# Sharing the evacuation of the attention output bank between the Scalar and Vector engines

A Trainium2 kernel in raw Bass, reviewed for correctness before it was run.

## The reference

~~~python
import numpy as np
import jax
import jax.numpy as jnp
def _softmax(x, axis=-1):
    return jax.nn.softmax(x, axis=axis)
def _gelu(x):
    return jax.nn.gelu(x, approximate=True)
def _silu(x):
    return jax.nn.silu(x)
def _sigmoid(x):
    return jax.nn.sigmoid(x)
def _layernorm(x, axis=-1, eps=1e-05):
    m = jnp.mean(x, axis=axis, keepdims=True)
    v = jnp.var(x, axis=axis, keepdims=True)
    return (x - m) / jnp.sqrt(v + eps)
def _scatter_add(tgt, idx, src, axis=0):
    return tgt.at[idx].add(src)
def _segment_sum(src, seg, n):
    return jax.ops.segment_sum(src, seg, n)
kernel_name = 'mk_seq_preln_d1_jaxref_r4_7b5705'
def setup_inputs(seed: int=0):
    np.random.seed(seed)
    _w = jnp.asarray
    def _L0_attn_setup():
        import jax, jax.numpy as jnp
        import numpy as np
        D_MODEL = 512
        N_HEADS = 32
        N_KV_HEADS = 8
        D_K = D_MODEL // N_HEADS
        REPS = N_HEADS // N_KV_HEADS
        B, S = (2, 512)
        key = jax.random.key(seed)
        ks = jax.random.split(key, 6)
        sd = 1.0 / np.sqrt(D_MODEL)
        return {'x': jax.random.normal(ks[0], (B, S, D_MODEL), jnp.float32), 'Wq': jax.random.normal(ks[1], (D_MODEL, N_HEADS * D_K), jnp.float32) * sd, 'bq': jnp.zeros((N_HEADS * D_K,), jnp.float32), 'Wk': jax.random.normal(ks[2], (D_MODEL, N_KV_HEADS * D_K), jnp.float32) * sd, 'bk': jnp.zeros((N_KV_HEADS * D_K,), jnp.float32), 'Wv': jax.random.normal(ks[3], (D_MODEL, N_KV_HEADS * D_K), jnp.float32) * sd, 'bv': jnp.zeros((N_KV_HEADS * D_K,), jnp.float32), 'Wo': jax.random.normal(ks[4], (N_HEADS * D_K, D_MODEL), jnp.float32) * sd, 'bo': jnp.zeros((D_MODEL,), jnp.float32)}
    _L0_attn_in = _L0_attn_setup()
    def _L0_ffn_setup():
        import jax, jax.numpy as jnp
        import numpy as np
        NUM_EXPERTS_PER_TOK = 2
        key = jax.random.key(seed)
        k1, k2, k3, k4 = jax.random.split(key, 4)
        B, S, D, O, E = (4, 512, 512, 512, 8)
        x = jax.random.normal(k1, (B, S, D), dtype=jnp.float32)
        gate_w = jax.random.normal(k2, (E, D), dtype=jnp.float32) * (1.0 / np.sqrt(D))
        expert_w = jax.random.normal(k3, (E, O, D), dtype=jnp.float32) * (1.0 / np.sqrt(D))
        expert_b = jax.random.normal(k4, (E, O), dtype=jnp.float32) * 0.01
        return {'x': x, 'gate_w': gate_w, 'expert_w': expert_w, 'expert_b': expert_b}
    _L0_ffn_in = _L0_ffn_setup()
    _d = {'L0_attn_x': _L0_attn_in['x'], 'L0_attn_Wq': _L0_attn_in['Wq'], 'L0_attn_bq': _L0_attn_in['bq'], 'L0_attn_Wk': _L0_attn_in['Wk'], 'L0_attn_bk': _L0_attn_in['bk'], 'L0_attn_Wv': _L0_attn_in['Wv'], 'L0_attn_bv': _L0_attn_in['bv'], 'L0_attn_Wo': _L0_attn_in['Wo'], 'L0_attn_bo': _L0_attn_in['bo'], 'L0_ffn_gate_w': _L0_ffn_in['gate_w'], 'L0_ffn_expert_w': _L0_ffn_in['expert_w'], 'L0_ffn_expert_b': _L0_ffn_in['expert_b']}
    _x0 = _d['L0_attn_x']
    _d['L0_attn_x'] = jax.random.normal(jax.random.fold_in(jax.random.key(seed), 1), (1, 2048, 512), dtype=_x0.dtype)
    del _x0
    return _d
def reference(L0_attn_x, L0_attn_Wq, L0_attn_bq, L0_attn_Wk, L0_attn_bk, L0_attn_Wv, L0_attn_bv, L0_attn_Wo, L0_attn_bo, L0_ffn_gate_w, L0_ffn_expert_w, L0_ffn_expert_b):
    def _L0_attn_ref(x, Wq, bq, Wk, bk, Wv, bv, Wo, bo):
        import jax, jax.numpy as jnp
        import numpy as np
        D_MODEL = 512
        N_HEADS = 32
        N_KV_HEADS = 8
        D_K = D_MODEL // N_HEADS
        REPS = N_HEADS // N_KV_HEADS
        B, S = (2, 512)
        b, s, _ = x.shape
        Q = (x @ Wq + bq).reshape(b, s, N_HEADS, D_K).transpose(0, 2, 1, 3)
        K = (x @ Wk + bk).reshape(b, s, N_KV_HEADS, D_K).transpose(0, 2, 1, 3)
        V = (x @ Wv + bv).reshape(b, s, N_KV_HEADS, D_K).transpose(0, 2, 1, 3)
        K = jnp.repeat(K, REPS, axis=1)
        V = jnp.repeat(V, REPS, axis=1)
        scores = jnp.einsum('bhqd,bhkd->bhqk', Q, K) / jnp.sqrt(jnp.float32(D_K))
        attn = jax.nn.softmax(scores, axis=-1)
        out = jnp.einsum('bhqk,bhkd->bhqd', attn, V)
        out = out.transpose(0, 2, 1, 3).reshape(b, s, N_HEADS * D_K)
        return out @ Wo + bo
    def _L0_ffn_ref(x, gate_w, expert_w, expert_b):
        import jax, jax.numpy as jnp
        import numpy as np
        NUM_EXPERTS_PER_TOK = 2
        B, S, D = x.shape
        xf = x.reshape(B * S, D)
        gate_logits = xf @ gate_w.T
        top_vals, top_idx = jax.lax.top_k(gate_logits, NUM_EXPERTS_PER_TOK)
        w = jax.nn.softmax(top_vals.astype(jnp.float32), axis=-1).astype(x.dtype)
        y_all = jnp.einsum('td,eod->teo', xf, expert_w) + expert_b[None, :, :]
        y_sel = jnp.take_along_axis(y_all, top_idx[:, :, None], axis=1)
        out = jnp.sum(y_sel * w[:, :, None], axis=1)
        return out.reshape(B, S, -1)
    x = L0_attn_x
    x = x + _L0_attn_ref(_layernorm(x, axis=-1), L0_attn_Wq, L0_attn_bq, L0_attn_Wk, L0_attn_bk, L0_attn_Wv, L0_attn_bv, L0_attn_Wo, L0_attn_bo)
    x = x + _L0_ffn_ref(_layernorm(x, axis=-1), L0_ffn_gate_w, L0_ffn_expert_w, L0_ffn_expert_b)
    return x
_drawn_inputs = setup_inputs
def setup_inputs(seed=0):
    import zlib
    import numpy as np
    out = dict(_drawn_inputs(seed))
    spreads = {'L0_attn_bq': (0.0, 0.312),
     'L0_attn_bk': (0.0, 0.8),
     'L0_attn_bv': (0.0, 0.1),
     'L0_attn_bo': (0.0, 0.1)}
    factors = {'L0_ffn_expert_b': 8.0}
    for name, (base, spread) in spreads.items():
        noise = np.random.default_rng([zlib.crc32(name.encode()), seed]).standard_normal(out[name].shape)
        drawn = base * np.exp(spread * noise) if base else spread * noise
        out[name] = jnp.asarray(drawn.astype(out[name].dtype))
    for name, factor in factors.items():
        out[name] = (out[name] * factor).astype(out[name].dtype)
    return out
~~~

## The kernel before

This version passed the check below.

Parts that the change does not touch are left out, as marked.

~~~python
from contextlib import ExitStack
import concourse.bass as bass
from concourse import mybir
ALU = mybir.AluOpType
ACT = mybir.ActivationFunctionType
AX = mybir.AxisListType
F32 = mybir.dt.float32
BF16 = mybir.dt.bfloat16
U32 = mybir.dt.uint32
F32R = mybir.dt.float32r
P = 128
EPS = 1e-5
def preln_attention_moe(nc, x, Wq, bq, Wk, bk, Wv, bv, Wo, bo, gate_w, expert_w, expert_b, out):
    _, T, D = x.shape
    E = gate_w.shape[1]
    KVD = Wk.shape[1]
    DK = 16
    G = KVD // DK
    REP = D // KVD
    KD = D // P
    CH = 512
    NC = T // CH
    TT = CH // P
    NKT = T // P
    NKC = T // CH
    N = G * NC
    SCALE = DK ** -0.5
    CROW = 3 * DK
    ROWS = CROW + 2
    HALVES = (0, 64)
    NQD = NKD = 3 * len(HALVES)
    PROJ = [(0, 0)] + [(0, u) for u in range(1, 5)] + [(c, 0) for c in range(1, NC)]
    EARLY = len(PROJ)
    PROJ += [(c, u) for c in range(1, NC) for u in (1, 2, 4, 3)]
    LAST = len(PROJ) - 1
    PROJ_BANK = [u if p < EARLY else [0, 1, 6, 7][u - 1] for p, (c, u) in enumerate(PROJ)]
    SLOTS = 4
    KSLOTS = 4
    BEHIND = 2
    SPLIT, TURN = 9, 11
    PRING = 16
    UNITS = NKT * REP
    SBANKS = [0, 1, 7]
    RING = [("score", u) for u in range(UNITS)]
    MUNITS = REP * TT * NKC // 2
    AHEAD = MUNITS - 2 * SPLIT
    def maximum_of(i, kt):
        return (i + 1, AHEAD + 2 * kt) if kt < SPLIT else (i + 2, 2 * (kt - SPLIT))
    NS = 2 * T // P + E - 1
    SR = 4
    PADS = E - 1
    NX = E * NKT + PADS
    FILL = 5
    TOK, FIRST, DIFF, RSTD, NMR, W = D, D + 1, D + 2, D + 4, D + 5, D + 6
    NO_TOKEN = 4.0 * T - 1.0
    EARLY_C = 2
    S1 = 2 * EARLY_C * TT - E + 1
    COUNTED = tuple(range(EARLY_C - 1, NC))
    GROUPS = NC - EARLY_C + 1
    S2 = S1 + (NS - S1) // 2
    TRING = 8
    S_EARLY = 2 * EARLY_C * TT + E - 1
    S_NEXT = 2 * (NC - 1) * TT + E - 1
    assert (NS - S1) % 2 == 0
    GV = KVD + E
    BLO = 64
    BROWS = BLO + E
    slots_x = nc.dram_tensor("slots_x", [NX * P, W], F32).ap()
    y_rows = nc.dram_tensor("y_rows", [2 * T, D], F32).ap()
    we_his = nc.dram_tensor("we_his", [E, KD, P, D], F32).ap()
    q_parts = nc.dram_tensor("q_parts", [2, D, T], F32).ap()
    k_parts = nc.dram_tensor("k_parts", [2, KVD, T], F32).ap()
    at_parts = nc.dram_tensor("at_parts", [2, D, T], F32).ap()
    sums_rec = nc.dram_tensor("sums_rec", [REP, CH], F32).ap()
# ... lines 75 to 77 left out
    with ExitStack() as ctx:
        def sb(name, shape, dt=F32):
            return ctx.enter_context(nc.sbuf_tensor(name, shape, dt))
        def in_turn(*turns):
            made = []
            for turn in turns:
                with ExitStack() as stack:
                    made.append([stack.enter_context(nc.sbuf_tensor(name, shape, dt)) for name, shape, dt in turn])
            return made
        def sem(name):
            return ctx.enter_context(nc.semaphore(name))
        bank = ctx.enter_context(nc.psum_tensor("bank", [P, 8, CH], F32))
# ... lines 90 to 119 left out
        SH = 2 * REP * TT
        assert SH == 32
        o_acc = sb("o_acc", [P, CH])
        sums = sb("sums", [P, CH // 32])
        rec_b = sb("rec_b", [P, CH])
        quarters = sb("quarters", [P, 32])
        pick = sb("pick", [P, TT, E])
# ... lines 127 to 145 left out
        tok_i = sb("tok_i", [P, TRING, 1], U32)
        (o_hl,), = in_turn([("o_hl", [P, 2, CH], F32R)])
        scratch_sb = sb("scratch", [P, CH])
        be_hl_sb = sb("be_hl", [P, D], F32R)
        scratch, be_hl = scratch_sb[:, :], be_hl_sb[:, :]
# ... lines 151 to 161 left out
        (xT, parts, qf), = in_turn(
            [("xT", [P, NC, KD, CH], F32), ("parts", [P, 5, 2, CH], F32R), ("qf", [P, 5, CH], F32)])
        with nc.sbuf_tensor("we_raw", [P, E, KD, D], F32) as we_raw:
            pass
# ... lines 166 to 171 left out
        (_, x_all), (_, q_st, arena_p, k_st, v_all) = in_turn(
            [("x_gap", [P, NKT * (W - D)], F32),
             ("x_all", [P, NKT, D], F32)],
            [("q_gap", [P, NKT * (W - D)], F32),
             ("q_st", [P, SLOTS, REP, CH], F32R),
             ("arena_p", [P, 8192], F32),
             ("k_st", [P, KSLOTS, T], F32R),
             ("v_all", [P, NKT, KVD], F32)])
        x2_all = sb("x2_all", [P, NKT, W])
        EA = 3
        (_, at_hi2, at_lo2, at_hi0, at_lo0, at_hi1, at_lo1), (we_hi, x2T_hi, x2T_lo), (_, wo_t, _) = in_turn(
            [("we_hi_early", [P, EA, KD, D], F32R), ("at_hi2", [P, KD, CH], F32R), ("at_lo2", [P, KD, CH], F32R),
             ("at_hi0", [P, KD, CH], F32R), ("at_lo0", [P, KD, CH], F32R), ("at_hi1", [P, KD, CH], F32R),
             ("at_lo1", [P, KD, CH], F32R)],
            [("we_hi", [P, E, KD, D], F32R), ("x2T_hi", [P, 2, KD, P], F32R), ("x2T_lo", [P, 2, KD, P], F32R)],
            [("we_hi_seven", [P, E - 1, KD, D], F32R), ("wo_t", [P, KD, D], F32), ("wo_t_end", [P, KD, D], F32)])
        lgT = pad_row[:, 0:CH]
        at_places = ((at_hi0, at_lo0), (at_hi1, at_lo1), (at_hi2, at_lo2))
        AT_PLACE = (0, 1, 2, 1)
# ... lines 191 to 193 left out
        v_flat = v_cur[:, :, :].rearrange("p n e -> p (n e)")
        fin = [(v_flat, pad_row[:, 0:D]), (rec_b[:, :], bo_sb[:, :]), (o_acc[:, :], scratch)]
        fin += [(xs[:, 0, 0:D], xs[:, 1, 0:D]), (xs[:, 2, 0:D], xs[:, 3, 0:D]),
                (ys[:, 0, :], ys[:, 1, :]), (ys[:, 2, :], ys[:, 3, :])]
        FIN = 3
        N_EARLY, N_NEXT = EARLY_C * TT, (NC - 1) * TT
# ... lines 200 to 207 left out
        bv_sb = arena_p[:, 7424:7936].rearrange("p (t n) -> p t n", t=TT)
        probs = arena_p[:, :].rearrange("p (r s) -> p r s", r=PRING)
        x0_dma = [sem(f"x0_dma{t}") for t in range(TT)]
        x_dma = [sem(f"x_dma{c}") for c in range(NC)]
# ... lines 212 to 240 left out
        p_ready = sem("p_ready")
        pv_done = sem("pv_done")
        v_ready = sem("v_ready")
        m_full = sem("m_full")
# ... lines 245 to 251 left out
        shift_dma = sem("shift_dma")
        o_ready = sem("o_ready")
        rec_ready = sem("rec_ready")
        o_dma = sem("o_dma")
# ... lines 256 to 259 left out
        o_hi = sem("o_hi")
        o_lo = sem("o_lo")
        at_dma = [sem(f"at_dma{b}") for b in range(3)]
        xr_dma = sem("xr_dma")
# ... lines 264 to 329 left out
        WO_BANKS, LG_BANK, RK_BANK, XT_BANK = (2, 3, 0, 1), 4, 5, 6
        TURN_WO, WO_GATES = (11, 12), (14, 15)
        LOGITS_AT, BACK_AT, RANKS_AT = {3: 2, 12: 3}, {4: 2, 13: 3}, {7: 2, 15: 3}
        GATES = {3: ("logits", 0), 5: ("back", 0), 7: ("logits", 1), 9: ("ranks", 0), 11: ("back", 1), 14: ("ranks", 1)}
        HEAD, UNROLL = S1 + 1, TRING
        LAPS = (NS - HEAD) // UNROLL
        REST = HEAD + LAPS * UNROLL
# ... lines 337 to 344 left out
        def first_pass(s):
            return isinstance(s, int) and s < SR
        def landed(b, slots):
            return 16 * len(range(b, slots, SR))
# ... lines 349 to 355 left out
        def _(pool):
# ... lines 357 to 405 left out
                pool.tensor_tensor(parts[:, u, 1, :], qf[:, u, :], parts[:, u, 0, :].bitcast(F32),
                                   ALU.subtract).then_inc(parts_ready, 1)
            pool.wait_ge(parts_stored, 16 * len(PROJ))
            pool.dma_start(bo_sb[:, :], bo.partition_broadcast(P)).then_inc(wc_dma, 16)
            pool.wait_ge(proj_full, len(PROJ))
            def load_expert(e):
                pool.dma_start(we_raw[:, bass.ds(e, 1), :, :].squeeze(1),
                               expert_w[bass.ds(e, 1)].squeeze(0).rearrange("(k p) n -> p k n", p=P)).then_inc(wc_dma, 16)
            load_expert(0)
            assert E == G
            pool.wait_ge(pool_step, 15)
            def scatter(n):
                c = n // TT
                if n == 0:
                    pool.wait_ge(fill_dma, 16 * -(-NX // FILL))
                    pool.wait_ge(tok_ready, NC - 1)
                if n % TT == 0:
                    pool.wait_ge(slots_ready, c + 1)
                    if c == NC - 1:
                        pool.wait_ge(tok_ready, NC)
                pool.wait_ge(nmr_ready, n + 1)
                for a in range(2):
                    pool.indirect_dma_start(slots_x, bass.IndirectOffsetOnAxis(ap=slot_i[:, a, n:n + 1], axis=0),
                                            x2_all[:, n, :], None).then_inc(sc_dma[c], 16)
            def shift_parts(j):
                pool.wait_ge(maxq_ready, j + 1)
                pool.tensor_scalar(negated[:, :], max_q[:, :], -1.0, None, ALU.mult).then_inc(neg_step, 1)
                pool.wait_ge(neg_step, 2 + 2 * (j - 1) + 1)
                pool.tensor_copy(parts_q[:, 0, :], negated[:, :]).then_inc(neg_step, 1)
                pool.wait_ge(neg_step, 2 + 2 * (j - 1) + 2)
                pool.tensor_tensor(parts_q[:, 1, :], negated[:, :], parts_q[:, 0, :].bitcast(F32),
                                   ALU.subtract).then_inc(neg_ready, 1)
            def divide_outputs(i):
                g, qc = (i - 1) // NC, (i - 1) % NC
                pool.wait_ge(o_ready, i + 1)
                for h in range(REP):
                    row = 32 * h + DK
                    pool.dma_start(sums[32 * h:32 * h + 32, :], o_acc[row:row + 1, :].rearrange("o (a q) -> o a q", a=32)
                                   ).then_inc(sums_dma, 16)
                pool.wait_ge(rec_ready, i)
                pool.dma_start(sums_rec.rearrange("h (a q) -> (h a) q", a=32), sums[:, :]).then_inc(rec_dma, 16)
                if i == N:
                    scatter(0)
                pool.wait_ge(rec_dma, 16 * i)
                for h in range(REP):
                    pool.dma_start(rec_b[32 * h:32 * h + DK, :], sums_rec[h].partition_broadcast(DK)).then_inc(recb_dma, 16)
                if i == N:
                    scatter(1)
                pool.wait_ge(recb_dma, 16 * REP * i)
                pool.tensor_tensor(o_acc[:, :], o_acc[:, :], rec_b[:, :], ALU.mult).then_inc(o_norm, 1)
                pool.wait_ge(o_norm, i)
                if i > 1:
                    pool.wait_ge(o_dma, 16 * REP * (i - 1))
                    pool.wait_ge(eh_dma, 16 * min(i, E * KD))
                pool.tensor_copy(o_hl[:, 0, :], o_acc[:, :]).then_inc(o_hi, 1)
                pool.wait_ge(o_hi, i)
                pool.tensor_tensor(o_hl[:, 1, :], o_acc[:, :], o_hl[:, 0, :].bitcast(F32), ALU.subtract).then_inc(o_lo, 1)
                if i < N - 1:
                    shift_parts(i + 1)
                pool.wait_ge(o_lo, 2 + i)
                for h in range(REP):
                    row = (g * REP + h) * DK
                    pool.dma_start(at_parts[:, row:row + DK, qc * CH:(qc + 1) * CH].rearrange("a d q -> d a q"),
                                   o_hl[32 * h:32 * h + DK, :, :].bitcast(F32)).then_inc(o_dma, 16)
            def split_weights(q, i):
                e, k, half = q // KD, q % KD, q % 2
                pool.wait_ge(wc_dma, 16 * (1 + e + 1))
                pool.wait_ge(o_dma, 16 * REP * i)
                pool.tensor_copy(o_hl[:, half, :], we_raw[:, e, k, :]).then_inc(eh_ready, 1)
                pool.wait_ge(eh_ready, q + 1)
                pool.tensor_tensor(we_lo[:, e, k, :], we_raw[:, e, k, :], o_hl[:, half, :].bitcast(F32),
                                   ALU.subtract).then_inc(elo_ready, 1)
                pool.dma_start(we_his[e, k], o_hl[:, half, :].bitcast(F32)).then_inc(eh_dma, 16)
            def residual(c):
                pool.wait_ge(s_full, UNITS * (N - NC + c + 1))
# ... lines 481 to 495 left out
            for i in range(1, N):
                if i % NC == 0:
                    pool.wait_ge(pv_done, PRING // REP + NKT * i)
                    place_values(i // NC)
                divide_outputs(i)
# ... lines 501 to 504 left out
                split_weights(i, i)
                if i % KD == KD // 2 and i // KD + 1 < E:
                    load_expert(i // KD + 1)
                if i >= N - NC + 1:
# ... lines 509 to 529 left out
        def _(sp):
# ... lines 531 to 549 left out
            def store_parts(p):
                c, u = PROJ[p]
                sp.wait_ge(parts_ready, p + 1)
                dst = k_parts if u == 0 else q_parts[:, (u - 1) * P:u * P, :]
                sp.dma_start(dst[:, :, c * CH:(c + 1) * CH].rearrange("a p s -> p a s"),
                             parts[:, u, :, :].bitcast(F32)).then_inc(parts_stored, 16)
            def load_keys(g, done):
# ... lines 557 to 560 left out
            def load_queries(j):
                g, qc, slot = j // NC, j % NC, j % SLOTS
                src = [q_parts[a].rearrange("(f d) s -> d f s", d=DK)[:, g * REP:(g + 1) * REP, qc * CH:(qc + 1) * CH]
                       for a in range(2)]
                for r in HALVES:
# ... lines 566 to 576 left out
            def load_attention(c):
# ... lines 578 to 583 left out
                for a in range(2):
                    sp.dma_start(at_hl[c][a][:, :, :].bitcast(F32),
                                 at_parts[a].rearrange("(k p) t -> p k t", p=P)[:, :, c * CH:(c + 1) * CH]).then_inc(at_dma[AT_PLACE[c]], 16)
            for p in range(5):
                store_parts(p)
# ... lines 589 to 602 left out
            for i in range(N):
# ... lines 604 to 608 left out
                if i + SLOTS < N:
                    sp.wait_ge(s_full, UNITS * (i + 1))
                    if i % NC == NC - 1 and i // NC + KSLOTS < G:
                        load_keys(i // NC + KSLOTS, kr_dma)
                        sp.wait_ge(kr_dma, 16 * NKD * (i // NC + KSLOTS))
# ... lines 614 to 616 left out
            def load_slots(s):
                b = ring(s)
                if not first_pass(s):
                    wait_first(xt_full, number(s) - SR + 1)
                    wait_first(meta_read, number(s) - SR + 1)
# ... lines 622 to 627 left out
            def store_tile(n):
                sp.wait_ge(fin_done, n + 1)
                sp.dma_start(out_t[:, n, :], x2_all[:, n, 0:D]).then_inc(out_dma, 16)
            assert E == 8 and EA == 3
            load_attention(0)
            load_attention(1)
            sp.wait_ge(eh_dma, 16 * E * KD)
            sp.wait_ge(pv_done, PRING // REP + NKT * N)
            load_attention(2)
            sp.wait_ge(sums_dma, 16 * REP * N)
# ... lines 638 to 661 left out
            FIRST_BACK = S_EARLY + 4
# ... lines 663 to 687 left out
        def _(act):
# ... lines 689 to 702 left out
            def evacuate_transposes(c):
                for t in range(TT):
                    act.wait_ge(t_full, c * TT + t + 1)
                    act.activation(xT[:, c, :, t * P:(t + 1) * P],
                                   bank[:, 6 + t % 2, :].rearrange("p (k s) -> p k s", k=KD),
                                   ACT.Copy).then_inc(t_evac, 1)
            def evacuate_projection(p):
                u = PROJ[p][1]
                act.wait_ge(proj_full, p + 1)
                bias = bk_sb[:, 0:1] if u == 0 else bq_sb[:, u - 1:u]
                act.activation(qf[:, u, :], bank[:, PROJ_BANK[p], :], ACT.Identity, bias=bias).then_inc(proj_evac, 1)
                act.wait_ge(proj_evac, p + 1)
                act.activation(parts[:, u, 0, :], qf[:, u, :], ACT.Copy).then_inc(hi_ready, 1)
            deviation(0)
            evacuate_transposes(0)
            act.wait_ge(b_dma, 32)
            deviation(1)
            for p in range(5):
                evacuate_projection(p)
            for c in range(1, NC):
                evacuate_transposes(c)
                if c < NC - 1:
                    deviation(c + 1)
                act.wait_ge(parts_stored, 16 * (4 + c))
                evacuate_projection(4 + c)
            for p in range(EARLY, LAST):
                if PROJ[p][1] == 1:
                    act.wait_ge(parts_stored, 16 * p)
                evacuate_projection(p)
                if p == EARLY + 3:
                    act.wait_ge(wo_dma, 16)
                    act.activation(wo_hi[:, :, :], wo_raw[:, :, :], ACT.Copy).then_inc(wo_split, 1)
                    act.activation(table_warm[:, 1:2], eps_sb[:, :], ACT.Exp)
            def copy_outputs(i):
                act.wait_ge(pv_done, PRING // REP + NKT * i)
                act.wait_ge(o_lo, 1 + i)
                act.activation(o_acc[:, :], bank[:, 6, :], ACT.Copy).then_inc(o_ready, 1)
            def round_(i):
                first = isinstance(i, int) and i == 0
                for u in range(UNITS):
                    if first and u == REP + 2:
                        evacuate_projection(LAST)
                    if not first and u == REP * (BEHIND - 1) + 3:
                        copy_outputs(i)
                    act.wait_ge(s_full, UNITS * i + u + 1)
                    if u % REP == 0:
                        act.wait_ge(pv_done, NKT * i + u // REP + 1)
                    act.activation(probs[:, u % PRING, :], bank[:, ring_bank(i, ("score", u)), :],
                                   ACT.Exp, scale=SCALE).then_inc(p_ready, 1)
            for i in range(N):
                round_(i)
            copy_outputs(N)
            def hi(dst, src):
                return act.activation(dst, src, ACT.Copy)
            def logits_evac(k):
                act.wait_ge(lg_full, k + 1)
                act.activation(lgT, bank[:, LG_BANK, :], ACT.Copy).then_inc(lgT_ready, 1)
            def deviation2(n):
                act.wait_ge(var_ready, n + 1)
                act.activation(std2[:, n:n + 1], mv2[:, n, 1:2], ACT.Sqrt, bias=eps_sb[:, 0:1]).then_inc(std2_ready, 1)
            for n in range(NKT):
                if n in LOGITS_AT:
                    logits_evac(LOGITS_AT[n])
                deviation2(n)
            def transposed_hi(s):
                q, b = number(s), ring(s, 2)
                act.wait_ge(xt_full, q + 1)
                hi(x2T_hi[:, b, :, :], bank[:, XT_BANK + b, :].rearrange("p (k s) -> p k s", k=KD)).then_inc(xt_hi, 1)
            def normalise_slots(s):
                b = ring(s)
                act.wait_ge(xs_dma[b], lap(s) * 16 + 16)
# ... lines 774 to 778 left out
            def output_evac(s):
                n, b = number(s), ring(s)
                act.wait_ge(y_full, n + 1)
                act.wait_ge(gate_ready, n + 1)
                if not first_pass(s):
                    act.wait_ge(y_dma[b], lap(s) * 16)
                act.activation(ys[:, b, :], bank[:, b, :], ACT.Identity, scale=gate[:, b, :]).then_inc(y_evac, 1)
            def slot_step(s):
                last = isinstance(s, int) and s >= NS - 2
                if not last and s != S1 - 2:
                    normalise_slots(later(s, 2))
                if s != NS - 1:
# ... lines 791 to 807 left out
        def _(pe):
# ... lines 809 to 817 left out
            def projection_step(p, k):
                c, u = PROJ[p]
                before_p = [q for q in range(p) if PROJ_BANK[q] == PROJ_BANK[p]]
                if k == 0 and before_p:
                    pe.wait_ge(proj_evac, before_p[-1] + 1)
                w = wk_sb[:, k, :] if u == 0 else wq_sb[:, k, (u - 1) * P:u * P]
# ... lines 824 to 864 left out
            def max_half(j, m, q):
                h, qt, half = m // (2 * TT), m // 2 % TT, m % 2
                if q == 0:
                    pe.wait_ge(m_done, MUNITS * j + m + 1)
                r = HALVES[q]
                return pe.matmul(bank[:, 2 + 2 * (m % 2) + q, :], q_st[r:r + CROW, j % SLOTS, h, qt * P:(qt + 1) * P],
                                 k_st[r:r + CROW, key_slot(j // NC), (2 * half + q) * CH:(2 * half + q + 1) * CH],
                                 start=True, stop=True)
            def max_unit(j, m):
# ... lines 874 to 885 left out
            def value_product(i, kt, part):
                if part == 0:
                    pe.wait_ge(p_ready, len(SBANKS) + UNITS * i + REP * (kt + 1))
                half = slice(part * CH // 2, (part + 1) * CH // 2)
                for h in range(REP):
                    mm = pe.matmul(bank[32 * h:32 * h + 32, 6, half], v_cur[:, kt, :],
                                   probs[:, (REP * kt + h) % PRING, half],
                                   start=(kt == 0 and part == 0), stop=(kt == NKT - 1 and part == 1),
                                   skip_group_check=True)
                if part == 1:
                    mm.then_inc(pv_done, 1)
            steps = [(p, k) for p in range(EARLY, LAST) for k in range(KD)]
            ALONE = 2
# ... lines 899 to 960 left out
                    pe.wait_ge(sum_ready, k + 1)
                    pe.matmul(bank[:, RK_BANK, 256:256 + E], ones[:, :], chosen_sum[:, k + 1, :], start=True, stop=True)
                if k > 0:
                    pe.wait_ge(sum_ready, k)
                    pe.matmul(out_.rearrange("p (n e) -> p n e", e=E), ones[:, :],
                              chosen_sum[:, k:k + 1, :].to_broadcast([P, TT, E]), start=True, stop=False)
                pe.matmul(out_, before[:, :], chosen[:, k * TT:(k + 1) * TT, :].rearrange("p n e -> p (n e)"),
                          start=(k == 0), stop=False)
                for t in range(TT - 1):
                    mm = pe.matmul(out_[:, (t + 1) * E:TT * E].rearrange("p (n e) -> p n e", e=E), ones[:, :],
                                   chosen[:, k * TT + t:k * TT + t + 1, :].to_broadcast([P, TT - 1 - t, E]),
                                   start=False, stop=(t == TT - 2))
                mm.then_inc(rank_full, 1)
            def gates_step(what, k):
                if what == "logits":
                    gate_logits(k)
                elif what == "back":
                    logits_back(k)
                else:
                    ranks(k)
            def attention_step(i, kt):
                j, m = maximum_of(i, kt)
                with_max = j < N
                if kt == 0:
                    pe.wait_ge(shift_dma, 1 + 128 * (i + 1))
                if kt == SPLIT and with_max:
                    pe.wait_ge(q_dma, 16 * NQD * (j + 1))
                    if j % NC == 0:
                        pe.wait_ge(kr_dma, 16 * NKD * (j // NC))
                def values(part):
                    if kt >= BEHIND:
                        if kt == BEHIND and part == 0:
                            pe.wait_ge(v_ready, i // NC + 1)
                            pe.wait_ge(proj_evac, len(PROJ))
                            pe.wait_ge(o_ready, i + 1)
                        value_product(i, kt - BEHIND, part)
                    elif i > 0:
                        value_product(i - 1, NKT + kt - BEHIND, part)
                    elif kt == 0:
                        projection_step(LAST, part)
                    elif part == 0:
                        projection_step(LAST, 2)
                        projection_step(LAST, 3)
                if with_max:
                    max_unit(j, m)
                score_unit(i, REP * kt)
                score_unit(i, REP * kt + 1)
                maxima_first = i > 0 and kt == BEHIND
                if with_max and maxima_first:
                    max_unit(j, m + 1)
                values(0)
                if with_max and not maxima_first:
                    max_unit(j, m + 1)
                score_unit(i, REP * kt + 2)
                score_unit(i, REP * kt + 3)
                values(1)
                if i == N - 2 and kt in TURN_WO:
                    for j in range(2):
                        turn_wo(2 * TURN_WO.index(kt) + j)
                if i == N - 2 and kt in WO_GATES:
                    wo_gates(WO_GATES.index(kt))
                if i == N - 1 and kt in GATES:
                    gates_step(*GATES[kt])
            for i in range(N):
                for kt in range(NKT):
                    attention_step(i, kt)
            for kt in range(NKT - BEHIND, NKT):
                for part in range(2):
                    value_product(N - 1, kt, part)
            def product(out_, lhs, rhs, first=True):
                terms = [(lhs[0], rhs[0]), (lhs[1], rhs[0]), (lhs[0], rhs[1])]
                for q, (a, w) in enumerate(terms):
                    for k in range(KD):
                        mm = pe.matmul(out_, a(k), w(k), start=(first and q == 0 and k == 0),
                                       stop=(q == 2 and k == KD - 1))
                return mm
            pe.wait_ge(p_ready, len(SBANKS) + UNITS * N)
# ... lines 1038 to 1042 left out
                    pe.wait_ge(x2_ready, n - len(WO_BANKS) + 1)
                product(bank[:, WO_BANKS[n % len(WO_BANKS)], :],
                        [lambda k: at_hl[c][0][:, k, q], lambda k: at_hl[c][1][:, k, q]],
                        [lambda k: wo_hi[:, k, :], lambda k: wo_lo[:, k, :]]).then_inc(wo_full, 1)
            for n in range(NKT):
                if n in LOGITS_AT:
                    gate_logits(LOGITS_AT[n])
                attention_tile(n)
                if n in BACK_AT:
                    logits_back(BACK_AT[n])
                if n in RANKS_AT:
                    ranks(RANKS_AT[n])
            def transpose_slots(s):
                q, b, b2 = number(s), ring(s), ring(s, 2)
                pe.wait_ge(xsn_ready, q + 1)
                pe.wait_ge(xt_evac, q + 1)
                for k in range(KD):
                    mm = pe.transpose(bank[:, XT_BANK + b2, k * P:(k + 1) * P], xs[:, b, k * P:(k + 1) * P], ident[:, :])
                mm.then_inc(xt_full, 1)
            def slot_step(s):
                n, b, b2 = number(s), ring(s), ring(s, 2)
                if s == S1:
                    pe.wait_ge(list_ready, 2)
                expert = pe.value_load(expert_i[0:1, bass.ds(n, 1)], min_val=0, max_val=E - 1)
                if s != NS - 1:
                    transpose_slots(later(s, 1))
                pe.wait_ge(xt_evac, 2 + n + 1)
                pe.wait_ge(y_evac, n + 1)
                pe.wait_ge(bias_chosen, n + 1)
                pe.matmul(bank[:, b, :], bias_row[:, b2:b2 + 1].to_broadcast([P, P]), be_hl, start=True, stop=False)
                product(bank[:, b, :], [lambda k: x2T_hi[:, b2, k, :], lambda k: x2T_lo[:, b2, k, :]],
                        [lambda k: we_hi[:, bass.ds(expert, 1), k, :].squeeze(1),
                         lambda k: we_lo[:, bass.ds(expert, 1), k, :].squeeze(1)], first=False).then_inc(y_full, 1)
            pe.wait_ge(x2_ready, NKT)
            pe.wait_ge(o_ready, N + 1)
            pe.wait_ge(elo_ready, E * KD)
            pe.wait_ge(hi_dma, 16 * E)
            pe.wait_ge(be_ready, 1)
            pe.wait_ge(list_ready, 1)
            transpose_slots(0)
            for s in range(HEAD):
                slot_step(s)
            with pe.Fori(0, LAPS) as m:
                for j in range(UNROLL):
                    slot_step((m, j))
            for s in range(REST, NS):
                slot_step(s)
        @block.vector
        def _(dve):
            for s, n in ((pv_done, PRING // REP), (m_done, 2),
                         (shift_dma, 1), (o_lo, 2), (o_ready, 1),
                         (xt_evac, 2), (y_evac, SR)):
                dve.sem_inc(s, n)
            dve.memset(eps_sb[:, :], EPS).then_inc(consts, 1)
            dve.memset(v_cur[:, :, DK:2 * DK], 1.0).then_inc(consts, 1)
            dve.memset(pad_row[:, :], 0.0).then_inc(consts, 1)
            dve.memset(wg_sb[:, :, :], 0.0).then_inc(consts, 1)
            dve.wait_ge(consts, 4)
            dve.memset(pad_row[:, TOK:TOK + 1], NO_TOKEN).then_inc(consts, 1)
            dve.wait_ge(ident_ready, 1)
            dve.reduce_sum(quarters[:, :], ident[:, :].rearrange("p (k e) -> p e k", e=32), AX.X).then_inc(consts, 1)
            def chain(s, base):
                n = [0]
                def link(ins):
                    n[0] += 1
                    ins.then_inc(s, 1)
                    dve.wait_ge(s, base + n[0])
                    dve.sem_inc(dve_passed, 1)
                return link
            STEPS_N = TT * 2 + 1
# ... lines 1113 to 1278 left out
                        link(dve.scalar_tensor_tensor(expert_f[:, 0, mine], pair_done[:, :, (a + 1) * E - 1], -float(E),
                                                      expert_f[:, 0, mine], ALU.mult, ALU.add))
                elif part == 2:
                    link(dve.tensor_tensor(pair_done[:, :, :], pair_done[:, :, :], flat(of), ALU.mult))
                    link(dve.reduce_sum(expert_f[:, 1, mine], pair_done[:, :, :], AX.X))
                    link(dve.scalar_tensor_tensor(expert_f[:, 1, mine], expert_f[:, 0, mine], float(NKT),
                                                  expert_f[:, 1, mine], ALU.mult, ALU.subtract))
                    link(dve.tensor_tensor(expert_f[:, 1, mine], expert_f[:, 1, mine], number_[:, :, 0], ALU.add))
                else:
                    link(dve.tensor_tensor(pair_done[:, :, :], expert_f[:, 2, mine].unsqueeze(2).to_broadcast(left),
                                           pair_no[:, :, :].to_broadcast(left), ALU.is_equal))
                    link(dve.tensor_tensor(pair_done[:, :, :], pair_done[:, :, :], flat(first), ALU.mult))
                    link(dve.reduce_sum(expert_f[:, 2, mine], pair_done[:, :, :], AX.X))
                    link(dve.tensor_tensor(expert_f[:, 1, mine], expert_f[:, 1, mine], expert_f[:, 2, mine], ALU.add))
                    list_out(lo, hi - lo)
            def turned_wo(j):
                dve.wait_ge(woT_full, j + 1)
                dve.tensor_copy(wo_t[:, j, :], bank[:, 2 + j, :]).then_inc(woT_evac, 1)
            def lower_wo():
                dve.wait_ge(wo_split, 1)
                dve.tensor_tensor(wo_lo[:, :, :], wo_raw[:, :, :], wo_hi[:, :, :], ALU.subtract).then_inc(wlo_ready, 1)
            def take_quarters():
                dve.wait_ge(wq_full, 1)
                dve.wait_ge(fill_dma, 16 * -(-NX // FILL))
                dve.tensor_copy(lgT, bank[:, LG_BANK, :]).then_inc(wq_evac, 1)
            def take_gates():
                both = bank[:, RK_BANK, 0:KD * 32].rearrange("p (k e) -> p k e", k=KD)
                dve.wait_ge(ww_full, 1)
                dve.tensor_copy(wowc[:, :, :], both).then_inc(ww_ready, 1)
            def logits_evac(k):
                dve.wait_ge(lg_full, k + 1)
                if k > 0:
                    dve.wait_ge(gl_full, k)
                dve.tensor_copy(lgT, bank[:, LG_BANK, :]).then_inc(lgT_ready, 1)
            def round_(i):
                def i_is(n):
                    return isinstance(i, int) and i == n
                last = i_is(N - 1)
                for kt in range(NKT):
                    for half in range(2):
                        j, m = maximum_of(i, kt)
                        if not isinstance(i, int) or j < N:
                            reduce_unit(j, m + half)
                        if kt == 5 and half == 0 and not i_is(0):
                            reciprocal_sums(i)
                    if kt == TURN and not last:
                        turn_shift(i + 1)
                    if kt == SPLIT - 1 and not last:
                        combine_max(i + 1)
                        dve.wait_ge(maxq_ready, i + 2)
            round_(0)
            with dve.Fori(1, N - 2) as i:
                round_(i)
            round_(N - 2)
            for j in range(KD):
                turned_wo(j)
            take_quarters()
            take_gates()
            lower_wo()
            logits_evac(0)
            reciprocal_sums(N - 1)
            choose_first(0)
            choose_second(0)
            logits_evac(1)
            place_rows(0)
            choose_first(1)
            choose_second(1)
            place_rows(1)
            dve.wait_ge(shift_dma, 1 + 128 * N)
            full_tiles()
            full_tiles_taken()
            def residual_add(n):
                tile = x2_all[:, n, 0:D]
                dve.wait_ge(wo_full, n + 1)
                dve.wait_ge(xb_ready, n + 1)
                dve.tensor_tensor(tile, bank[:, WO_BANKS[n % len(WO_BANKS)], :], tile, ALU.add).then_inc(x2_ready, 1)
            def statistics(n):
                dve.wait_ge(x2_ready, n + 1)
# ... lines 1357 to 1438 left out
            ADD_AT = [S_EARLY + 2 + n for n in range(N_EARLY)] + [S_NEXT + 4 + n for n in range(TT)]
# ... lines 1440 to 1455 left out
_INS = ["L0_attn_x", "L0_attn_Wq", "L0_attn_bq", "L0_attn_Wk", "L0_attn_bk", "L0_attn_Wv", "L0_attn_bv",
        "L0_attn_Wo", "L0_attn_bo", "L0_ffn_gate_w", "L0_ffn_expert_w", "L0_ffn_expert_b"]
def kernel(**inputs):
# ... lines 1459 to 1463 left out
    for name in _INS:
# ... lines 1465 to 1473 left out
        args.append(nc.dram_tensor(f"in_{name}", a.shape, mybir.dt.from_np(a.dtype), kind="ExternalInput").ap())
    out = nc.dram_tensor("out_y", arrays["in_L0_attn_x"].shape, F32, kind="ExternalOutput").ap()
# ... lines 1476 to 1479 left out
~~~

## The change

Each round's attention output sits in PSUM bank 6 and must be copied to `o_acc` before the next round's value products can overwrite it. The change halves that copy: the Scalar engine takes columns 0 to 255 and the Vector engine takes columns 256 to 511, so the Scalar engine gets back to its exponentials sooner. Each half increments `o_ready` once, and the consumers wait for `1 + 2 * i` in place of `i + 1`. The Vector copy sits in its round loop at the step where the last value product of the previous round completes.

~~~diff
--- before.py
+++ after.py
@@ -436,9 +436,9 @@
                 pool.tensor_tensor(parts_q[:, 1, :], negated[:, :], parts_q[:, 0, :].bitcast(F32),
                                    ALU.subtract).then_inc(neg_ready, 1)
             def divide_outputs(i):
                 g, qc = (i - 1) // NC, (i - 1) % NC
-                pool.wait_ge(o_ready, i + 1)
+                pool.wait_ge(o_ready, 1 + 2 * i)
                 for h in range(REP):
                     row = 32 * h + DK
                     pool.dma_start(sums[32 * h:32 * h + 32, :], o_acc[row:row + 1, :].rearrange("o (a q) -> o a q", a=32)
                                    ).then_inc(sums_dma, 16)
@@ -735,9 +735,9 @@
                     act.activation(table_warm[:, 1:2], eps_sb[:, :], ACT.Exp)
             def copy_outputs(i):
                 act.wait_ge(pv_done, PRING // REP + NKT * i)
                 act.wait_ge(o_lo, 1 + i)
-                act.activation(o_acc[:, :], bank[:, 6, :], ACT.Copy).then_inc(o_ready, 1)
+                act.activation(o_acc[:, 0:CH // 2], bank[:, 6, 0:CH // 2], ACT.Copy).then_inc(o_ready, 1)
             def round_(i):
                 first = isinstance(i, int) and i == 0
                 for u in range(UNITS):
                     if first and u == REP + 2:
@@ -991,9 +991,9 @@
                     if kt >= BEHIND:
                         if kt == BEHIND and part == 0:
                             pe.wait_ge(v_ready, i // NC + 1)
                             pe.wait_ge(proj_evac, len(PROJ))
-                            pe.wait_ge(o_ready, i + 1)
+                            pe.wait_ge(o_ready, 1 + 2 * i)
                         value_product(i, kt - BEHIND, part)
                     elif i > 0:
                         value_product(i - 1, NKT + kt - BEHIND, part)
                     elif kt == 0:
@@ -1073,9 +1073,9 @@
                 product(bank[:, b, :], [lambda k: x2T_hi[:, b2, k, :], lambda k: x2T_lo[:, b2, k, :]],
                         [lambda k: we_hi[:, bass.ds(expert, 1), k, :].squeeze(1),
                          lambda k: we_lo[:, bass.ds(expert, 1), k, :].squeeze(1)], first=False).then_inc(y_full, 1)
             pe.wait_ge(x2_ready, NKT)
-            pe.wait_ge(o_ready, N + 1)
+            pe.wait_ge(o_ready, 1 + 2 * N)
             pe.wait_ge(elo_ready, E * KD)
             pe.wait_ge(hi_dma, 16 * E)
             pe.wait_ge(be_ready, 1)
             pe.wait_ge(list_ready, 1)
@@ -1309,8 +1309,12 @@
                 dve.wait_ge(lg_full, k + 1)
                 if k > 0:
                     dve.wait_ge(gl_full, k)
                 dve.tensor_copy(lgT, bank[:, LG_BANK, :]).then_inc(lgT_ready, 1)
+            def copy_outputs(i):
+                dve.wait_ge(pv_done, PRING // REP + NKT * i)
+                dve.wait_ge(o_lo, 1 + i)
+                dve.tensor_copy(o_acc[:, CH // 2:CH], bank[:, 6, CH // 2:CH]).then_inc(o_ready, 1)
             def round_(i):
                 def i_is(n):
                     return isinstance(i, int) and i == n
                 last = i_is(N - 1)
@@ -1318,8 +1322,10 @@
                     for half in range(2):
                         j, m = maximum_of(i, kt)
                         if not isinstance(i, int) or j < N:
                             reduce_unit(j, m + half)
+                        if kt == BEHIND - 1 and half == 1 and not i_is(0):
+                            copy_outputs(i)
                         if kt == 5 and half == 0 and not i_is(0):
                             reciprocal_sums(i)
                     if kt == TURN and not last:
                         turn_shift(i + 1)
~~~

## The check

The check is the build for the chip, then a run in the instruction-level simulator with its race detector on. The run must end, and the outputs must be finite and agree with the reference within bounds. The ways it can end:

A. it passes
B. a data race: two accesses to the same memory (SBUF, PSUM or DRAM) that nothing orders, a PSUM bank conflict among them
C. a semaphore race: a wait that different increments can meet, or an increment or clear that is not ordered with a wait and can change what the wait sees
D. deadlock or hang: instructions wait on each other for ever, whether the build finds the cycle, the simulator stops, or the run times out
E. NaN or inf turns up in an output or on the way
F. wrong values: finite, but they differ from the reference by more than the check allows
G. a read of memory that was never written or still holds another tile's data, or an access out of bounds
H. the build refuses the kernel: no space, an operand or instruction that the hardware rules do not allow, or a check of the builder such as low-precision accumulation
I. the chip stops the program with an error

## The review, before the run

**Constants.** `G` = 8, `NC` = 4, so `N` = 32. `NKT` = 16, `REP` = 4 and `PRING // REP` = 4. The Vector engine seeds `o_ready` with 1, `o_lo` with 2 and `pv_done` with 4.

**Count of `o_ready` (highest risk).** Every consumer now expects two increments per index.
- The Scalar engine calls `copy_outputs(i)` in `round_(i)` for i = 1..31, because it loops `for i in range(N)`. It then calls `copy_outputs(N)`, so it makes 32 increments.
- The Vector engine calls its new `copy_outputs(i)` only inside its own `round_`. That runs as `round_(0)` (skipped by `not i_is(0)`), `with dve.Fori(1, N - 2) as i`, then `round_(N - 2)`. The `Fori` end is exclusive, since `round_(N - 2)` follows it. The copies therefore cover i = 1..30.
- There is no Vector `round_(N - 1)`, because no maxima remain there. The old code shows this by calling `reciprocal_sums(N - 1)` by hand after `logits_evac(0)`. The change adds no matching `copy_outputs(N - 1)` or `copy_outputs(N)`. The helper is new in this scope, so unchanged code left out of view cannot call it.

With numbers: after i = 30, `o_ready` = 1 + 2·30 = 61. The Scalar half of i = 31 makes it 62. In round 31 at `kt == BEHIND`, TensorE executes `pe.wait_ge(o_ready, 1 + 2 * i)`, which needs 63. Pool's `divide_outputs(31)` needs 63 too.

The only other increment left is the Scalar `copy_outputs(32)`. It needs `pv_done` at 4 + 16·32 = 516 and `o_lo` at 33. The first needs TensorE's round-31 value products, and the second needs Pool's `divide_outputs(31)`. Both are stuck behind 63.

The Vector engine cannot help. It goes on to `logits_evac(0)`, whose `lg_full` comes from `GATES[3]` in round 31, and TensorE is stopped at kt = 2. All four engines wait for ever.

**Rounds 1..30.** The Vector copy waits for `pv_done` at 4 + 16·i, reached by `value_product(i - 1, 15, 1)` in TensorE's step kt = 1. TensorE emits both maxima of kt = 1 before it, and the Vector engine has already reduced them. At kt = 2 `max_unit` has two bank pairs. `o_lo` at 1 + i comes from `divide_outputs(i - 1)`, whose reciprocal ran in the previous Vector round. No cycle was found here.

**Can mixed increments meet a wait early?** The Scalar copy i + 1 needs `o_lo` at i + 2. That follows `divide_outputs(i)`, which needs both halves of i. A fast engine cannot stand in for a slow one, so this is safe.

**`o_acc`.** The two writers take disjoint columns. Both wait for `o_lo`, so Pool has finished reading the previous contents. Pool reads only after both halves. Safe.

**Bank 6 written again.** TensorE writes round i's first product only after both copies, through `1 + 2 * i`. Safe.

**Bank 6 read by two engines.** Nothing orders the Scalar read against the Vector read of the same bank on all partitions. The Trainium skill's page "PSUM — Partial Sum Buffer" says that two engines on one bank and quadrant collide on the chip, two reads included, even at disjoint columns. If the detector counts a pair of reads, this shows at i = 1, long before round 31. An ordinary race detector needs a write in the pair, so this is the main rival outcome.

**Shapes and numerics.** Both halves are [128, 256] fp32 copies with matching slices. Columns 256 to 511 for i = 31 and 32 would hold wrong data, but the run cannot get that far.

**Least trust.** The tail of the Vector program after `round_(N - 2)`, where the last two half copies are missing.

Chances: A 1%, B 21%, C 2%, D 73%, E 0.5%, F 1%, G 0.5%, H 0.5%, I 0.5%.

Forecast: D

## The result

The version failed with a data race.

~~~text
PsumBankConflict: PSUM bank conflict (core 0): DVE READ(bank) and the earlier Activation READ(bank) both use PSUM bank 6, partitions 0-31, and nothing orders them: the earlier instruction is Activation instruction #140 and engine DVE is only synchronized with Activation instructions through #137. Two engines may not access one 2048-byte PSUM bank within the same 32-partition quadrant at the same time, reads included and whether or not their bytes overlap (here partitions 0-127 on Activation and 0-127 on DVE): the bank is one single-ported RAM per partition and the hardware does not arbitrate. On trn2 the NEFF runs to completion and NRT reports TRAINIUM_NC_ERROR_TYPE_PSUM_COLLISION (NRT_EXEC_COMPLETED_WITH_ERR, code 1004), a colliding read can return corrupted data and a colliding Activation or DVE write is mostly dropped; measured for every pairing of a PE write, an Activation read or write and a DVE read or write in one block, clean across quadrants and across banks. Order the two with a semaphore wait, or put them on different banks. (neuron-cc's scheduler fences such pairs, in a pass concourse does not run; Tile serializes the accesses to each PSUM bank.)
Prior Instruction I-3560 : ACT Activation wait:S[o_lo]>=2 out=[dt.float32@o_acc_set:[[512, 128], [1, 256]]] in=[dt.float32@bank_set+3072:[[4096, 128], [1, 256]], 0, 1, 0] func=ActivationFunctionType.Copy  update:S[o_ready]++1
Current Instruction I-22903 : DVE TensorCopy wait:S[o_lo]>=R[DVE_tmp_22877] out=[dt.float32@o_acc_set+256:[[512, 128], [1, 256]]] in=[dt.float32@bank_set+3328:[[4096, 128], [1, 256]]]  update:S[o_ready]++1
~~~

## The repair

A later version passed the same check. Against the failing version:

~~~diff
--- before.py
+++ after.py
@@ -730,19 +730,22 @@
                     act.wait_ge(parts_stored, 16 * p)
                 evacuate_projection(p)
                 if p == EARLY + 3:
                     act.wait_ge(wo_dma, 16)
                     act.activation(wo_hi[:, :, :], wo_raw[:, :, :], ACT.Copy).then_inc(wo_split, 1)
                     act.activation(table_warm[:, 1:2], eps_sb[:, :], ACT.Exp)
             def copy_outputs(i):
                 act.wait_ge(pv_done, PRING // REP + NKT * i)
                 act.wait_ge(o_lo, 1 + i)
-                act.activation(o_acc[:, 0:CH // 2], bank[:, 6, 0:CH // 2], ACT.Copy).then_inc(o_ready, 1)
+                if i >= N - 1:
+                    act.activation(o_acc[:, :], bank[:, 6, :], ACT.Copy).then_inc(o_ready, 2)
+                else:
+                    act.activation(o_acc[:, 0:CH // 2], bank[:, 6, 0:CH // 2], ACT.Copy).then_inc(o_ready, 1)
             def round_(i):
                 first = isinstance(i, int) and i == 0
                 for u in range(UNITS):
                     if first and u == REP + 2:
                         evacuate_projection(LAST)
                     if not first and u == REP * (BEHIND - 1) + 3:
                         copy_outputs(i)
                     act.wait_ge(s_full, UNITS * i + u + 1)
                     if u % REP == 0:
@@ -1305,20 +1308,19 @@
                 both = bank[:, RK_BANK, 0:KD * 32].rearrange("p (k e) -> p k e", k=KD)
                 dve.wait_ge(ww_full, 1)
                 dve.tensor_copy(wowc[:, :, :], both).then_inc(ww_ready, 1)
             def logits_evac(k):
                 dve.wait_ge(lg_full, k + 1)
                 if k > 0:
                     dve.wait_ge(gl_full, k)
                 dve.tensor_copy(lgT, bank[:, LG_BANK, :]).then_inc(lgT_ready, 1)
             def copy_outputs(i):
-                dve.wait_ge(pv_done, PRING // REP + NKT * i)
-                dve.wait_ge(o_lo, 1 + i)
+                dve.wait_ge(o_ready, 2 * i)
                 dve.tensor_copy(o_acc[:, CH // 2:CH], bank[:, 6, CH // 2:CH]).then_inc(o_ready, 1)
             def round_(i):
                 def i_is(n):
                     return isinstance(i, int) and i == n
                 last = i_is(N - 1)
                 for kt in range(NKT):
                     for half in range(2):
                         j, m = maximum_of(i, kt)
                         if not isinstance(i, int) or j < N:
~~~

## Which parts matter

Each of these was run through the same check:

- only the part of the repair at lines 739 to 739 (from `act.activation(o_acc[:, 0:CH // 2], bank[:, 6, 0:CH // 2], ACT.Copy).t`) of the failing version: failed with a data race, as before
- only the part of the repair at lines 1314 to 1315 (from `dve.wait_ge(pv_done, PRING // REP + NKT * i)`) of the failing version: deadlocked ("DeadlockException: Deadlock detected! / simulate(): machine quiescent with 10 timeline(s) still parked — deadlock: /   core 0 I-1346: parked on SemWait { wait: SyncWait { sync_type: semaphore, id: 149, ant_name: Some("o_ready"), wait_mode: sem_ge_imm, wait_value: Some(63), wait_reg: None }, receive_overhead_ns: 8 }")

## Why

**The fault.** The change splits the copy out of PSUM bank 6 between two engines and gives both halves the same gate. The Scalar half and the new Vector half each wait for `pv_done` at `PRING // REP + NKT * i` and for `o_lo` at `1 + i`. Neither waits for the other. As soon as TensorE's last value product and Pool's last use of `o_acc` are counted, both may read bank 6.

The columns are disjoint, 0 to 255 and 256 to 511. That does not separate the reads, because both cover partitions 0-127 of one bank. The message shows this in its addresses: `bank_set+3072` is 6 · 512, and `bank_set+3328` lies 256 elements further, still inside bank 6.

**Which trip.** The earlier instruction waits for `S[o_lo]>=2`, and `1 + i` = 2 gives i = 1. The Vector instruction holds its wait value in a register, so its trip has to be counted. Vector copies begin at i = 1. The copy of i = 2 needs `o_lo` at 3. That follows Pool's `divide_outputs(1)`, which waits for `o_ready` at 3 and so comes after the Scalar copy of i = 1. Only the Vector copy of i = 1 can be unordered with that Scalar copy, so the conflict appears at the first trip that has two copies.

**A second fault behind it.** The consumers now wait for `1 + 2 * i`, but the Vector engine copies only for i = 1 to 30, from `Fori(1, N - 2)` and `round_(N - 2)` with N = 32. After i = 30 `o_ready` is 61, and the Scalar half of i = 31 makes it 62.

- TensorE in round 31 reaches `pe.wait_ge(o_ready, 1 + 2 * i)`, which needs 63, before `value_product(31, 0, 0)`.
- Pool's `divide_outputs(31)` needs 63 at its first wait.
- The Scalar engine's only later increment is in `copy_outputs(32)`. It first waits for `pv_done` at 516, from TensorE products that come after TensorE's stopped wait. It also waits for `o_lo` at 33, from Pool work that comes after Pool's stopped wait.

The failing version never gets that far, because the race stops it first.

**What the repair does.** The Vector lines replace both old waits with `dve.wait_ge(o_ready, 2 * i)`. Before the copies of index i the count is 2i − 1, and the Scalar half raises it to 2i. The Vector read therefore starts only after the Scalar read has completed. The dropped waits on `pv_done` and `o_lo` are still covered, since the Scalar copy made them. This is a real ordering and not a way of silencing the check.

The Scalar lines under `if i >= N - 1` copy the whole bank and add 2. For i = 31 the count goes from 61 to 63, and for i = 32 it goes to 65, the value of `1 + 2 * N`.

**What the partial runs decide.** The Scalar part alone fails with the same race, so it does not touch the reported fault. The Vector part alone removes the race and then deadlocks on `o_ready` with `wait_value: Some(63)`. So the Vector lines cure the reported fault, the Scalar lines cure the second one, and the version needs both to pass.

**Not settled.** TensorE and Pool both wait for 63, and the deadlock text does not say which engine owns I-1346. The cost of the repair in time is not shown; the two halves now run one after the other.

## On a chip

Yes, if the two reads overlap in time, which nothing prevents. The Trainium skill's page "PSUM — Partial Sum Buffer" reports a Scalar read and a Vector read on one bank and quadrant as a measured `PSUM_COLLISION`, disjoint columns included, with the run ending in status 1004 and colliding readers mostly getting wrong data. This version would not run to its end, because its waits for 63 in round 31 are never met. No chip run of this kernel is shown.

## The review in hindsight

The review found the reported fault but forecast D. Under "Bank 6 read by two engines" it wrote that nothing orders the two reads, and that if a pair of reads counts, "this shows at i = 1, long before round 31". That settles which fault comes first.

The step that went wrong is "An ordinary race detector needs a write in the pair, so this is the main rival outcome." It assumed a generic detector without support. The page cited two sentences earlier says that two reads on one bank and quadrant collide on the chip, so a check that models the chip has reason to refuse them. The two `copy_outputs` bodies already showed the fault, with identical waits and the same `bank[:, 6, ...]`.

The deadlock reasoning was sound as a second fault. The run with only the Vector part of the repair parked on `o_ready` at 63, the number the review had worked out.

## What to carry to other kernels

When one PSUM evacuation is split between the Scalar and Vector engines, look for a wait that orders the two reads. Disjoint columns of one bank over the same partitions are still a conflict, even with no write. When a semaphore gains a second incrementer, count each engine's increments over every trip, the peeled first and last trips included, against the largest value waited for. When two faults are found, ask which one stops the run first under the check in use, and expect that curing it can expose the other.
